# A change to a kernel

A Trainium2 kernel in raw Bass. Each change is traced through the code before it is run; then its result is given, and at the end why.

## The inputs

The reference program's inputs, by name, type and shape:

~~~text
L0_attn_x: float32 [16, 256, 128]
L0_attn_ln_g: float32 [128]
L0_attn_ln_b: float32 [128]
L0_attn_w_qkv: float32 [1024, 128]
L0_attn_w_out: float32 [128, 512]
L0_ffn_router_w: float32 [128, 8]
L0_ffn_router_b: float32 [8]
L0_ffn_sw1: float32 [128, 256]
L0_ffn_sb1: float32 [256]
L0_ffn_sw2: float32 [256, 128]
L0_ffn_sb2: float32 [128]
L0_ffn_rw1: float32 [8, 128, 256]
L0_ffn_rb1: float32 [8, 256]
L0_ffn_rw2: float32 [8, 256, 128]
L0_ffn_rb2: float32 [8, 128]
L1_attn_ln_w: float32 [128]
L1_attn_ln_b: float32 [128]
L1_attn_uv_w: float32 [640, 128]
L1_attn_uv_b: float32 [640]
L1_attn_gamma: float32 [2, 128]
L1_attn_beta: float32 [2, 128]
L1_attn_w: float32 [127]
L1_attn_o_w: float32 [128, 256]
L1_attn_o_b: float32 [128]
L1_ffn_gate_w: float32 [32, 128]
L1_ffn_gate_bias: float32 [32]
L1_ffn_expert_gate: float32 [32, 64, 128]
L1_ffn_expert_up: float32 [32, 64, 128]
L1_ffn_expert_down: float32 [32, 128, 64]
L1_ffn_shared_gate: float32 [128, 128]
L1_ffn_shared_up: float32 [128, 128]
L1_ffn_shared_down: float32 [128, 128]
~~~

## The kernel

This version passes the check below. Parts that the changes do not touch are left out, as marked.

~~~python
from contextlib import ExitStack
import numpy as np
import concourse.bass as bass
from concourse import mybir
F32 = mybir.dt.float32
F32R = mybir.dt.float32r
BF16 = mybir.dt.bfloat16
ALU = mybir.AluOpType
ACT = mybir.ActivationFunctionType
AX_X = mybir.AxisListType.X
P = 128
SEQS, SEQ, D = 16, 256, 128
# ... lines 13 to 15 left out
STEPS = SEQS // G
LAST = STEPS - 1
# ... lines 18 to 54 left out
        self.engine, self.met = engine, {}
# ... lines 56 to 59 left out
def two_layers(nc, A, out):
    pe, act, dve, pool, sp = nc.tensor, nc.scalar, nc.vector, nc.gpsimd, nc.sync
    with ExitStack() as ctx:
# ... lines 63 to 78 left out
        for name, whole in (("wqk", wqk_whole), ("wv", wv_whole), ("uvw", uvw_whole)):
# ... lines 80 to 181 left out
        scratch1 = nc.dram_tensor("scratch1", (E1, TOK), F32).ap()
# ... lines 183 to 197 left out
        def columns1(s):
            return yc[1 if s == LAST else 0]
# ... lines 200 to 211 left out
            "y0_turned", "z0_turned", "y1_turned", "z1_turned"))
        Y0_HIGH, Y0_LOW, Y1_COLS, Y1_HIGH, Y1_LOW = (event(n) for n in (
            "y0_high", "y0_low", "y1_cols", "y1_high", "y1_low"))
        Z0_HIGH, Z0_COLS, Z0_LOW, Z1_HIGH, Z1_COLS, Z1_LOW = (event(n) for n in (
            "z0_high", "z0_cols", "z0_low", "z1_high", "z1_cols", "z1_low"))
        WQK_SPLIT, WV_SPLIT, UVW_SPLIT = event("wqk_split"), event("wv_split"), event("uvw_split")
        PROJECTED, SWAPPED, STRAIGHT, TURNED_K, TURNED_Q, ROPED_K, ROPED = (event(n, PAIRS) for n in (
            "projected", "swapped", "straight", "turned_k", "turned_q", "roped_k", "roped"))
        VALUES, VALUE_ROWS = event("values", TILES), event("value_rows", TILES)
        SCORES, MAXIMA, INVERTED, WEIGHED, OUT_COLS = (event(n, UNITS) for n in (
            "scores", "maxima", "inverted", "weighed", "out_cols"))
        EXPS, TRANSPOSED, PT = (event(n, 2 * UNITS) for n in ("exps", "transposed", "pt"))
        DEN_TURNED, DEN_COPIED, NORMALISED = event("den_turned"), event("den_copied"), event("normalised", PAIRS)
        LOGITS0, LOGITS0_ROWS, LOGITS0_LESS, EXP0, WEIGHTS0, WEIGHTS0_TURNED, WT0 = (event(n) for n in (
            "logits0", "logits0_rows", "logits0_less", "exp0", "weights0", "weights0_turned", "wt0"))
        UP0, GELU, DOWN0 = (event(n, 2 * (E0 + 1)) for n in ("up0", "gelu", "down0"))
        WEIGHTED0, ADDED0 = event("weighted0", E0), event("added0", E0 - 2)
        ATTENTION_OUT, JOINED0 = event("attention_out"), event("joined0")
        LAY0, ROWS0, X1, X1S = event("lay0"), event("rows0"), event("x1"), event("x1s")
        LOGITS1, TANH1, WEIGHTS1, WEIGHTS1_TURNED, WT1 = (
            event(n) for n in ("logits1", "tanh1", "weights1", "weights1_turned", "wt1"))
        UV, UV_SILU, AFFINE, SWAPPED1, TURNED1, ROPED1 = (event(n, k) for n, k in (
            ("uv", 3), ("uv_silu", 3), ("affine", 2), ("swapped1", 2), ("turned1", 2), ("roped1", 2)))
        V1, V1_BIASED, V1_SILU, QK1, KERNEL1, KV1, GATED = (event(n, 2) for n in (
            "v1", "v1_biased", "v1_silu", "qk1", "kernel1", "kv1", "gated"))
        GATE, SILU, UP, HH_WEIGHED, DOWN = (event(n, CH1 + 1) for n in (
            "gate", "silu", "up", "hh_weighed", "down"))
        HH_POOL, HH_DVE = event("hh_pool", CH1 - 2), event("hh_dve", 2)
        GATED_OUT, LAY1, ROWS1, OUT_ROWS = event("gated_out"), event("lay1"), event("rows1"), event("out_rows")
        HIGH, LOW = event("high"), event("low", 13)
        DVE_OWN, POOL_OWN = Chain(semaphore("dve_own")), Chain(semaphore("pool_own"))
        def wb_layer0(k, s):
            return WB[k], 16 * (s + 1) + 64 * max(0, s - 1)
        def wb_layer1(n, s):
            return WB[n % RING], 16 * min(s + 2, STEPS) + 64 * s + 32 * (n // RING + 1)
        def hh_event(s, c):
            if c < 0:
                return HH_WEIGHED.at(s, 0)
            return HH_POOL.at(s, c) if c < CH1 - 2 else HH_DVE.at(s, c - (CH1 - 2))
        def spread(ap, dims):
            return bass.AP(tensor=ap.tensor, offset=ap.offset, ap=[list(ap.ap[0])] + [list(d) for d in dims])
        def seqs(ap):
            return ap.rearrange("p (g t) -> p g t", g=G)
        def table(rope, i):
            return spread(rope[:, i, :], [(0, G), (1, SEQ)])
        first_loads = ["cols", "wqk", "wv", "rope0", "rw0", "gw", "w1"]
        load_order = first_loads + [n for n in weights if n not in first_loads]
        def load(engine, name):
            t, src = weights[name]
            engine.dma_start(t[tuple(slice(None) for _ in t.shape)], src).then_inc(LOADED[name], 16)
        staged = [("sgu", 0)] + [(n, c) for n in ("eg", "eu") for c in range(0, CH1, 4)]
        SPLIT_RW0, SPLIT_W1, SPLIT_STAGED = 0, 1, 4
        def staging(n):
            name, c = staged[n]
            chunks = 2 if name == "sgu" else 4
            half = gu[:, n % 2, :].rearrange("p (c k) -> p c k", k=P)[:, 0:chunks, :]
            src = A["sgu"] if name == "sgu" else A[name][:, c:c + 4, :]
            parts = [sgu[:, part, :, :] if name == "sgu" else {"eg": eg, "eu": eu}[name][:, part, c:c + 4, :]
                     for part in range(2)]
            return half, src, parts
        def sp_program():
            w = Waits(sp)
            sp.dma_start(xin[:, 0, :, :], A["x"][0]).then_inc(*X[0].one)
            for n, name in enumerate(load_order):
                if n % 2 == 0:
                    load(sp, name)
            sp.dma_start(xin[:, 1, :, :], A["x"][1]).then_inc(*X[1].one)
            def stage(n):
                if n >= 2:
# ... lines 281 to 287 stand in the diff
                    w.wait_ge(*WT0.at(s))
                for k in range(RING):
                    w.wait_ge(*(wb_layer0(k, 0) if s == 1 else wb_layer1(RING + k, s - 2)) if s else (WB[k], 0))
                if s:
                    by_token = bass.AP(tensor=scratch0.tensor, offset=0, ap=[[1, P], [P, E0 * TILES]])
                    with nc.allow_non_contiguous_dma(reason="a weight of 4 bytes goes to each row"):
# ... lines 294 to 299 stand in the diff
                for k in range(RING):
                    if s == 1:
                        w.wait_ge(*WEIGHTED0.at(0, 2 * k + 1))
                    elif s:
                        w.wait_ge(*HH_WEIGHED.at(s - 2, 1 + 2 * (RING + k) + 1))
                    src = bass.AP(tensor=scratch0.tensor, offset=2 * k * TOK,
                                  ap=[[0, P], [TOK, 2], [1, TOK]])
                    sp.dma_start(wb[:, 2 * k:2 * k + 2, :], src).then_inc(WB[k], 16)
            def weights_layer1(s, n):
                k = n % RING
                if n == 0:
                    w.wait_ge(*WT1.at(s))
                    sp.dma_start(scratch1, wt1[:, :]).then_inc(*SCRATCH1.one)
                w.wait_ge(*SCRATCH1.at(s))
                if n >= RING:
                    w.wait_ge(*HH_WEIGHED.at(s, 1 + 2 * (n - RING) + 1))
                elif s < LAST:
                    w.wait_ge(*WEIGHTED0.at(s + 1, 2 * k + 1))
                else:
                    w.wait_ge(*HH_WEIGHED.at(s - 1, 1 + 2 * (RING + k) + 1))
                for par in range(2):
                    src = bass.AP(tensor=scratch1.tensor, offset=(4 * n + par) * TOK,
                                  ap=[[0, 64], [2 * TOK, 2], [1, TOK]])
                    sp.dma_start(wb[64 * par:64 * par + 64, 2 * k:2 * k + 2, :], src).then_inc(WB[k], 16)
            def denominators(s):
                w.wait_ge(*DEN_COPIED.at(s))
                w.wait_ge(*DEN_WIDE.at(s - 1))
                sp.dma_start(scratch2, wden).then_inc(*SCRATCH2.one)
                w.wait_ge(*SCRATCH2.at(s))
                if s == 1:
                    w.wait_ge(*Z1_TURNED.at(0))
                else:
                    w.wait_ge(*GATED.at(s - 1))
                w.wait_ge(*UVW_SPLIT.at(0))
                w.wait_ge(*HH_POOL.at(s - 2))
                w.wait_ge(*HH_DVE.at(s - 2))
                w.wait_ge(*OUT.at(s - 2))
                for par in range(2):
                    src = bass.AP(tensor=scratch2.tensor, offset=par * TOK,
                                  ap=[[0, 64], [2 * TOK, PAIRS], [1, TOK]])
                    sp.dma_start(wide[64 * par:64 * par + 64, :, :], src).then_inc(*DEN_WIDE.one)
            def output(s):
                w.wait_ge(*OUT_ROWS.at(s))
                sp.dma_start(out[s], orow[:, :, :]).then_inc(*OUT.one)
            for s in range(STEPS):
                if s == 0:
                    stage(0)
                    stage(1)
                    stage(2)
                    stage(3)
                    stage(4)
# ... lines 351 to 356 stand in the diff
                    stage(6)
                denominators(s)
                if s:
                    for n in range(RING):
                        weights_layer1(s - 1, n)
                if s + 2 < STEPS:
                    w.wait_ge(*X1.at(s))
                    sp.dma_start(xin[:, s % 2, :, :], A["x"][s + 2]).then_inc(*X[s % 2].one)
# ... lines 365 to 371 stand in the diff
            sp.wait_ge(*OUT.at(LAST))
        def pe_program():
            w = Waits(pe)
            freed = {}
            def take(k):
                if k in freed:
                    w.wait_ge(*freed[k])
            def turn_rows(src, k, done, emptied):
                take(k)
                for t in range(TILES):
                    m = pe.transpose(bank(k)[:, t * P:(t + 1) * P], src[:, t, :], ident[:, :])
                m.then_inc(*done.one)
                freed[k] = emptied
            def long_product(k, high, low, moving):
                pe.matmul(bank(k), high, moving[:, 0, :], start=True, stop=False)
                pe.matmul(bank(k), high, moving[:, 1, :], start=False, stop=False)
                return pe.matmul(bank(k), low, moving[:, 0, :], start=False, stop=True)
            def turn_y0(s, k):
                w.wait_ge(*Y0_ROWS.at(s))
                turn_rows(y0r, k, Y0_TURNED, Y0_LOW.at(s))
            def turn_z0(s, k):
                w.wait_ge(*Z0_ROWS.at(s))
                turn_rows(z0r, k, Z0_TURNED, Z0_LOW.at(s))
            def turn_y1(s, k):
                w.wait_ge(*Y1_ROWS.at(s))
                turn_rows(y1r, k, Y1_TURNED, Y1_COLS.at(s))
            def turn_z1(s, k):
                w.wait_ge(*Z1_ROWS.at(s))
                turn_rows(z1r, k, Z1_TURNED, Z1_LOW.at(s))
            def project(s, p, k):
                w.wait_ge(*WQK_SPLIT.at(0))
                w.wait_ge(*Z0_HIGH.at(s))
                take(k)
                for part in range(2):
                    pe.matmul(bank(k), wqk[:, part, p * P:(p + 1) * P], zc[:, 0, :], start=part == 0, stop=False)
                w.wait_ge(*Z0_LOW.at(s))
                pe.matmul(bank(k), wqk[:, 0, p * P:(p + 1) * P], zc[:, 1, :],
                          start=False, stop=True).then_inc(*PROJECTED.one)
                freed[k] = (ROPED if s else STRAIGHT).at(s, p)
            def values(s, t, k):
                w.wait_ge(*WV_SPLIT.at(0))
                take(k)
                for part in range(2):
                    pe.matmul(bank(k), zc[:, 0, t * P:(t + 1) * P], wv[:, part, :], start=part == 0, stop=False)
                pe.matmul(bank(k), zc[:, 1, t * P:(t + 1) * P], wv[:, 0, :],
                          start=False, stop=True).then_inc(*VALUES.one)
                freed[k] = VALUE_ROWS.at(s, t)
            def scores(s, u):
                p, g = u // G, u % G
                banks = [score_bank(u, par) for par in range(2)]
                for b in banks:
                    take(b)
                    pe.matmul(ps[:, b, P:3 * P], short_ident[:, :],
                              mask[:, :, :].rearrange("p q k -> p (q k)"), start=True, stop=False,
                              skip_group_check=True)
                w.wait_ge(*ROPED_K.at(s, p))
                w.wait_ge(*ROPED.at(s, p))
                for qt in range(2):
                    for par, b in enumerate(banks):
                        rows = slice(64 * par, 64 * par + 64)
                        q0 = g * SEQ + qt * P
                        m = pe.matmul(ps[:, b, qt * SEQ:(qt + 1) * SEQ], qr[rows, p, q0:q0 + P],
                                      kr[rows, p, g * SEQ:(g + 1) * SEQ], start=False, stop=True,
                                      skip_group_check=True)
                m.then_inc(*SCORES.one)
                for par, b in enumerate(banks):
                    freed[b] = EXPS.at(s, 2 * u + par)
            def turn(s, u, par):
                k = TURN_BANKS[par]
                w.wait_ge(*EXPS.at(s, 2 * u + par))
# ... lines 442 to 612 left out
            def attention(s):
                first, second = s == 0, s == 1
                if first:
# ... lines 616 to 618 left out
                for u in range(UNITS):
                    if u and (second or s > 1 and u > 2):
                        weigh(s, u - 1)
                    turn(s, u, 0)
                    if u and first or u == 2 and s > 1:
# ... lines 624 to 633 left out
                    if u == 0 and second:
                        rows0(0, score_bank(0, 1))
                    if u == 5 and first:
                        turn_weights0(s, score_bank(5, 1))
                    if u == 4 and second:
                        turn_z1(0, score_bank(4, 1))
                    if u == 5 and second:
                        uv(0, 2, 0, 3)
                    if u == 6 and second:
                        uv(0, 0, 1, 4)
                        v1(0, 0, 5)
                    if u == 6 and not second:
                        up0_half(s, E0, 0)
                    if u == 7 and not second:
                        up0_half(s, E0, 1)
                if second:
# ... lines 650 to 655 left out
                if second:
# ... lines 657 to 659 left out
            def experts0(s):
                x, n, more = s - 1, s + 1, s < LAST
# ... lines 662 to 740 left out
            def experts1(s):
                x, n, more = s - 1, s + 1, s < LAST
# ... lines 743 to 817 left out
            up1(LAST, -1)
            up1(LAST, 0)
            down1(LAST, -1)
            up1(LAST, 1)
            gated_out(LAST)
            up1(LAST, 2)
            for c in range(CH1):
                down1(LAST, c)
                if c + 3 < CH1:
                    up1(LAST, c + 3)
            rows1(LAST, 4)
        def act_program():
# ... lines 830 to 848 left out
            def y1_high(s):
                w.wait_ge(*Y1_COLS.at(s))
                if s < LAST:
# ... lines 852 to 885 left out
            def exp0(s):
                w.wait_ge(*LOGITS0_LESS.at(s))
                act.activation(pr0[:, :, :], lg0[:, :, :], ACT.Exp).then_inc(*EXP0.one)
# ... lines 889 to 901 left out
                act.activation(hid[:, n % 4, :], bank(UPS0[n % 2]), ACT.Gelu,
                               bias=cols[:, C_B1 + 2 * e + c:C_B1 + 2 * e + c + 1],
                               scale=1.0).then_inc(*GELU.one)
            def lay1(s):
                w.wait_ge(*DOWN.at(s))
                act.activation(lay[:, :], bank(ACC), ACT.Identity, bias=cols[:, C_OB:C_OB + 1],
                               scale=1.0).then_inc(*LAY1.one)
            def normalise(layer, twice, s, dst, src, done):
                w.wait_ge(*SHIFT[layer].at(s))
                for t in range(TILES):
                    m = act.activation(dst[:, t, :], src[:, t, :], ACT.Identity,
                                       bias=shift[:, layer, twice, t:t + 1],
                                       scale=rstd[:, layer, twice, t:t + 1])
                m.then_inc(*done.one)
            def y0_rows(s):
                if s > 1:
                    w.wait_ge(*ADDED0.at(s - 1))
                normalise(0, 0, s, y0r, xin[:, s % 2, :, :], Y0_ROWS)
            def z0_rows(s):
                w.wait_ge(*X1S.at(s - 2))
                normalise(0, 1, s, z0r, xin[:, s % 2, :, :], Z0_ROWS)
            def y1_rows(s):
                normalise(1, 0, s, y1r, x1, Y1_ROWS)
            def z1_rows(s):
                w.wait_ge(*NORMALISED.at(s))
                normalise(1, 1, s, z1r, x1, Z1_ROWS)
            def tanh1(s, k):
                w.wait_ge(*LOGITS1.at(s))
                act.activation(er1[:, :], bank(k)[:, 0:TILES * E1], ACT.Tanh, scale=0.5).then_inc(*TANH1.one)
            def wt1_copy(s, k):
                w.wait_ge(*WEIGHTS1_TURNED.at(s))
                w.wait_ge(*SCRATCH1.at(s - 1))
                copy(wt1[:, :], bank(k)[0:E1, :], WT1)
            def uv_silu(s, c, i, dst, k):
                w.wait_ge(*UV.at(s, i))
                if s == 0 and c == 2:
                    w.wait_ge(*LOW.at(0, SPLIT_STAGED + len(staged) - 1))
                elif s == 0:
                    w.wait_ge(*WEIGHED.at(1, 6 + c))
                act.activation(dst, bank(k), ACT.Silu, bias=cols[:, C_UVB + c:C_UVB + c + 1],
                               scale=1.0).then_inc(*UV_SILU.one)
            def affine1(s):
                w.wait_ge(*UV_SILU.at(s, 0))
                w.wait_ge(*QK1.at(s - 1))
                if s == 0:
                    w.wait_ge(*V1_BIASED.at(0))
                for i in range(2):
                    act.activation(affine(s, i), bs[:, :], ACT.Identity, bias=cols[:, C_BETA + i:C_BETA + i + 1],
                                   scale=cols[:, C_GAMMA + i:C_GAMMA + i + 1]).then_inc(*AFFINE.one)
            def v1_silu(s, h):
                w.wait_ge(*V1_BIASED.at(s, h))
                act.activation(vrow[h][:, :, :], vrow[h][:, :, :], ACT.Silu).then_inc(*V1_SILU.one)
            def silu(s, c):
                w.wait_ge(*GATE.at(s, c + 1))
                if c >= 2:
                    w.wait_ge(*hh_event(s, c - 3))
                else:
                    if s < LAST:
                        w.wait_ge(*NORMALISED.at(s + 1))
                    if s:
                        w.wait_ge(*hh_event(s - 1, (14, 15, 13)[c + 1]))
                act.activation(sgl[:, (c + 1) % 3, :], bank(UPS1[2 * ((c + 1) % 2)]), ACT.Silu).then_inc(*SILU.one)
            def attention(s):
                first, second = s == 0, s == 1
                if first or second:
                    exps(s, 0, 0)
                    exps(s, 0, 1)
                for u in range(1, UNITS):
# ... lines 970 to 976 stand in the diff
                    if u == 6 and first:
                        wt0_copy(s, score_bank(5, 1))
                    if u == 5 and second:
                        z1_cols(0, score_bank(4, 1))
                    exps(s, u, 1)
                    if u == 2 and s > 1:
                        out_cols(s, 0)
                    if u == 3 and second:
                        z1_rows(0)
                if second:
                    uv_silu(0, 2, 0, bs[:, :], 3)
                    out_cols(s, 6)
                    uv_silu(0, 0, 1, ut[0][0], 4)
                    v1_silu(0, 0)
                    out_cols(s, 7)
                    denominators(s, 6)
                    uv_silu(0, 1, 2, ut[0][1], 0)
                    v1_silu(0, 1)
                    gelu(s, E0)
                    gelu_half(s, 0, 0)
                else:
                    gelu_half(s, E0, 0)
                    out_cols(s, 6)
                    gelu_half(s, E0, 1)
                    gelu_half(s, 0, 0)
                    out_cols(s, 7)
                    denominators(s, 6)
                gelu_half(s, 0, 1)
                if second:
                    affine1(0)
            def experts0(s):
                x, n, more = s - 1, s + 1, s < LAST
                if more:
                    z0_rows(n)
                gelu(s, 1)
                if more:
                    z0_cols(n, 3)
                gelu(s, 2)
                gelu(s, 3)
                if s > 1:
                    wt1_copy(x, 6)
                gelu(s, 4)
                gelu(s, 5)
                if s == 0:
                    y0_rows(n)
                gelu(s, 6)
                if more:
                    value_rows(n, 0, 3)
                if s == 0:
                    y0_high(n, 6)
                gelu(s, 7)
                if more:
                    value_rows(n, 1, 6 if s else 3)
                    value_rows(n, 2, 3 if s else 2)
                if more:
                    value_rows(n, 3, 6 if s else 3)
            def experts0_and_chain1(s):
                x, n = s - 1, s + 1
                y1_rows(x)
                gelu(s, 1)
                y1_cols(x, 3)
                z0_rows(n)
                gelu(s, 2)
                y1_high(x)
                tanh1(x, 3)
                gelu(s, 3)
                z0_cols(n, 6)
                gelu(s, 4)
                gelu(s, 5)
                gelu(s, 6)
                value_rows(n, 0, 3)
                gelu(s, 7)
                value_rows(n, 1, 3)
                value_rows(n, 2, 3)
                value_rows(n, 3, 3)
                wt1_copy(x, 3)
            def experts1(s):
                x, n, more = s - 1, s + 1, s < LAST
                silu(x, -1)
                silu(x, 0)
                if more:
                    y0_rows(n)
                silu(x, 1)
                if more:
                    y0_high(n, 3)
                silu(x, 2)
                z1_rows(s)
                silu(x, 3)
                z1_cols(s, 6)
                silu(x, 4)
                y1_rows(s)
                silu(x, 5)
                uv_silu(s, 2, 0, bs[:, :], 3)
                affine1(s)
                y1_cols(s, 6)
                silu(x, 6)
                uv_silu(s, 0, 1, ut[s][0], 2)
                uv_silu(s, 1, 2, ut[s][1], 3)
                silu(x, 7)
                tanh1(s, 2)
                silu(x, 8)
                v1_silu(s, 0)
                silu(x, 9)
                v1_silu(s, 1)
                if not more:
                    y1_high(s)
                for c in range(10, 15):
                    silu(x, c)
                if not more:
                    wt1_copy(s, 6)
                silu(x, 15)
# ... lines 1088 to 1093 stand in the diff
            act.activation(short_ident[:, :], ident[:, :], ACT.Identity).then_inc(*SHORT_IDENT.one)
            z0_rows(0)
            y0_rows(0)
            z0_cols(0, 6)
            y0_high(0, 7)
            for t, k in enumerate((4, 5, 4, 5)):
                value_rows(0, t, k)
            for s in range(STEPS):
                attention(s)
                if s == 1:
                    experts0_and_chain1(s)
                else:
                    experts0(s)
                if s:
                    experts1(s)
            for c in range(-1, CH1):
                silu(LAST, c)
            lay1(LAST)
        def dve_program():
            w = Waits(dve)
            def own(instruction):
                instruction.then_inc(*DVE_OWN.one())
                w.wait_ge(*DVE_OWN.last())
            def variance(layer, src):
                for t in range(TILES):
                    m = dve.bn_stats(stats[:, layer, t, :], src[:, t, :])
                own(m)
                for t in range(TILES):
                    m = dve.bn_aggr(mv[:, layer, t, :], stats[:, layer, t, :])
                own(m)
                dve.tensor_scalar(ve[:, layer, 0, :], mv[:, layer, :, 1], EPS, None, ALU.add)
                dve.tensor_scalar(ve[:, layer, 1, :], mv[:, layer, :, 1], 1.0 + EPS, EPS * EPS,
                                  ALU.mult, ALU.add).then_inc(*VARIANCE[layer].one)
            def variance0(s):
                w.wait_ge(*X[s % 2].at(s // 2))
                variance(0, xin[:, s % 2, :, :])
            def variance1(s):
                w.wait_ge(*X1.at(s))
                variance(1, x1)
            def shifts(layer, s):
                w.wait_ge(*RSTD[layer].at(s))
                mean = mv[:, layer, :, 0]
                dve.scalar_tensor_tensor(
                    out=shift[:, layer, :, :], in0=spread(mean, [(0, 2), (2, TILES)]), scalar=-1.0,
                    in1=rstd[:, layer, :, :], op0=ALU.mult, op1=ALU.mult).then_inc(*SHIFT[layer].one)
            def y0_low(s, k):
                w.wait_ge(*Y0_HIGH.at(s))
                dve.tensor_tensor(columns0(s)[:, 1, :], bank(k), columns0(s)[:, 0, :].bitcast(F32),
                                  ALU.subtract).then_inc(*Y0_LOW.one)
            def z0_low(s, k):
                w.wait_ge(*Z0_COLS.at(s))
                dve.tensor_tensor(zc[:, 1, :], bank(k), zc[:, 0, :].bitcast(F32), ALU.subtract).then_inc(*Z0_LOW.one)
            def z1_low(s, k):
                w.wait_ge(*Z1_COLS.at(s))
                dve.tensor_tensor(zc[:, 1, :], bank(k), zc[:, 0, :].bitcast(F32), ALU.subtract).then_inc(*Z1_LOW.one)
            def split_wqk():
                w.wait_ge(LOADED["wqk"], 16)
                own(dve.tensor_copy(wqk[:, 0, :], wqk_whole))
                dve.tensor_tensor(wqk[:, 1, :], wqk_whole, wqk[:, 0, :].bitcast(F32),
                                  ALU.subtract).then_inc(*WQK_SPLIT.one)
            def y1_low(s):
                w.wait_ge(*Y1_HIGH.at(s))
                dve.tensor_tensor(columns1(s)[:, 1, :], y1f[s], columns1(s)[:, 0, :].bitcast(F32),
                                  ALU.subtract).then_inc(*Y1_LOW.one)
            def rope_in(s, p, k):
                h = p % 2
                w.wait_ge(LOADED["rope0"], 16)
                w.wait_ge(*PROJECTED.at(s, p))
                w.wait_ge(*(ROPED.at(s, p - 2) if p >= 2 else KV1.at(s - 2)))
# ... lines 1163 to 1176 left out
            def maxima(s, u):
                first, second = score_bank(u, 0), score_bank(u, 1)
                w.wait_ge(*SCORES.at(s, u))
                w.wait_ge(*(EXPS.at(s, 2 * (u - 3) + 1) if u >= 3 else EXPS.at(s - 1)))
                parts = [(first, 0, 2)] if second == first + 1 else [(first, 0, 1), (second, 1, 1)]
# ... lines 1182 to 1230 left out
            def route0_weights(s):
                w.wait_ge(*EXP0.at(s))
                w.wait_ge(*SCRATCH0.at(s - 1))
                own(dve.tensor_reduce(sm0[:, :], pr0[:, :, :], AX_X, ALU.add))
                own(dve.reciprocal(mx0[:, :], sm0[:, :]))
                own(dve.tensor_tensor(pr0[:, :, :], pr0[:, :, :], spread(mx0[:, :], [(1, TILES), (0, E0)]),
                                      ALU.mult))
                dve.scalar_tensor_tensor(
                    out=wr0[:, :, :].rearrange("p e t -> p t e"), in0=mr0[:, :, :], scalar=TAKEN, in1=pr0[:, :, :],
                    op0=ALU.is_equal, op1=ALU.mult).then_inc(*WEIGHTS0.one)
# ... lines 1241 to 1270 left out
            def out_rows(s, k):
# ... lines 1272 to 1274 left out
                w.wait_ge(*GATED.at(min(s + 1, LAST)))
# ... lines 1276 to 1318 left out
            def v1_bias(s, h, k):
                w.wait_ge(LOADED["vb"], 16)
                w.wait_ge(*V1.at(s, h))
                w.wait_ge(*ROPED_K.at(min(s + 1, LAST)))
                dve.tensor_tensor(vrow[h][:, :, :], bank(k).rearrange("p (t e) -> p t e", e=GE),
                                  spread(vb[:, :], [(0, 2), (1, GE)]), ALU.add).then_inc(*V1_BIASED.one)
            def rope1_add(s, i):
                w.wait_ge(LOADED["rope1"], 16)
                own(dve.tensor_tensor(seqs(affine(s, i)), seqs(affine(s, i)), table(rope1, 0), ALU.mult))
                w.wait_ge(*TURNED1.at(s, i))
                dve.tensor_tensor(qa1[:, i, :], affine(s, i), qs1[:, i, :], ALU.add).then_inc(*ROPED1.one)
            r = relb[:, :, :]
            flipped = bass.AP(tensor=r.tensor, offset=r.offset + SEQ - 1,
                              ap=[list(r.ap[0]), [SEQ, 2], [-1, SEQ]])
            def kernel1(s, g, k):
                w.wait_ge(LOADED["relb"], 16)
                w.wait_ge(*QK1.at(s, g))
                own(dve.scalar_tensor_tensor(
                    out=kk[s][:, g, :, :], in0=bank(k).rearrange("p (j i) -> p j i", i=SEQ),
                    scalar=float(D) ** -0.5, in1=flipped, op0=ALU.mult, op1=ALU.add))
                dve.scalar_tensor_tensor(
                    out=kk[s][:, g, :, :], in0=kk[s][:, g, :, :], scalar=0.0, in1=kk[s][:, g, :, :],
                    op0=ALU.max, op1=ALU.mult).then_inc(*KERNEL1.one)
            def gate1(s, g, k):
                w.wait_ge(*KV1.at(s, g))
                w.wait_ge(*UV_SILU.at(s, 2))
                if s == 0:
                    w.wait_ge(*LOGITS1.at(0))
                    w.wait_ge(*Y1_LOW.at(0))
                for ec in range(2):
                    m = dve.tensor_tensor(
                        gu[:, ec, g * SEQ:(g + 1) * SEQ], bank(k)[:, ec * SEQ:(ec + 1) * SEQ],
                        ut[s][ec][:, g * SEQ:(g + 1) * SEQ], ALU.mult)
                m.then_inc(*GATED.one)
            def weighted(s, c):
                h, k = (c + 1) % len(hh), UPS1[2 * ((c + 1) % 2) + 1]
                w.wait_ge(*UP.at(s, c + 1))
                if c < 0:
                    w.wait_ge(*DOWN.at(s - 1))
                    w.wait_ge(*SILU.at(s, 0))
                    dve.tensor_tensor(hh[h], bank(k), sgl[:, 0, :], ALU.mult).then_inc(*HH_WEIGHED.one)
                    return
                if c >= 5:
                    w.wait_ge(*DOWN.at(s, c - 5))
                w.wait_ge(*wb_layer1(c // 2, s))
                dve.tensor_tensor(hh[h], bank(k), wb[:, c % (2 * RING), :], ALU.mult).then_inc(*HH_WEIGHED.one)
                if c >= CH1 - 2:
                    w.wait_ge(*SILU.at(s, c + 1))
                    w.wait_ge(*HH_WEIGHED.at(s, c + 1))
                    dve.tensor_tensor(hh[h], hh[h], sgl[:, (c + 1) % 3, :], ALU.mult).then_inc(*HH_DVE.one)
            def split_high(high, whole):
                dve.tensor_copy(high, whole).then_inc(*HIGH.one)
            def attention(s):
                first, second = s == 0, s == 1
                if first:
                    maxima(s, 0)
                    maxima(s, 1)
                    route0_logits(0, 6)
                    rope_out(s, 1, 3)
                    rope_in(s, 3, 1)
                for u in range(UNITS):
                    pt_copy(s, u, 0)
                    pt_copy(s, u, 1)
                    if u < UNITS - 2:
                        maxima(s, u + 2)
                    if u == 0 and s > 1:
                        out_rows(s - 2, 1)
                    invert(s, u)
                    if u == 0 and second:
                        x1_rows(0, score_bank(0, 1))
# ... lines 1389 to 1395 stand in the diff
                    if u == 2 and first:
                        route0_less(s)
                    if u == 4 and first:
                        route0_weights(s)
                    if u == 5 and first:
                        variance0(1)
                    if u == 4 and second:
                        z1_low(0, score_bank(4, 1))
                    if u == 6 and second:
                        v1_bias(0, 0, 5)
                if second:
                    v1_bias(0, 1, 2)
                    variance0(2)
                if first:
                    shifts(0, 1)
            def experts0(s):
                x, n, first, more = s - 1, s + 1, s == 0, s < LAST
                if s > 1:
                    route1_mask(x)
                    route1_top(x)
                    route1_weights(x)
                if more:
                    z0_low(n, 3)
                weigh0(s, 0)
                if more:
                    rope_in(n, 0, 2)
                weigh0(s, 1)
                if more:
                    rope_in(n, 1, 3)
                    rope_out(n, 0, 2)
                weigh0(s, 2)
                if more:
                    rope_in(n, 2, 6)
                    rope_out(n, 1, 3)
                weigh0(s, 3)
                if more:
                    rope_in(n, 3, 2)
                    rope_out(n, 2, 6)
                weigh0(s, 4)
                if more:
                    rope_out(n, 3, 2)
                if first:
                    y0_low(n, 6)
                weigh0(s, 5)
                weigh0(s, 6)
                if first:
                    route0_logits(n, 6)
                    route0_top(n)
                    route0_less(n)
                join0(s)
                if first:
                    maxima(n, 0)
                weigh0(s, 7)
                lay0(s)
                if first:
                    maxima(n, 1)
            def experts0_and_chain1(s):
                x, n = s - 1, s + 1
                swap1(x, 0)
                swap1(x, 1)
                shifts(0, n)
                rope1_add(x, 0)
                rope1_add(x, 1)
                weigh0(s, 0)
                kernel1(x, 0, 6)
                kernel1(x, 1, 2)
                weigh0(s, 1)
                y1_low(x)
# ... lines 1464 to 1472 left out
                route1_top(x)
                weigh0(s, 4)
                rope_in(n, 1, 2)
                rope_out(n, 0, 6)
                route1_weights(x)
                rope_out(n, 1, 2)
                weigh0(s, 5)
                rope_in(n, 2, 6)
                weigh0(s, 6)
                rope_in(n, 3, 2)
                rope_out(n, 2, 6)
                join0(s)
                weigh0(s, 7)
                lay0(s)
                rope_out(n, 3, 2)
            def experts1(s):
                x, n, more = s - 1, s + 1, s < LAST
                weighted(x, -1)
                x1_rows(s, 6)
                weighted(x, 0)
                variance1(s)
                weighted(x, 1)
                if more:
                    y0_low(n, 3)
                weighted(x, 2)
                shifts(1, s)
                weighted(x, 3)
                z1_low(s, 6)
                weighted(x, 4)
                if more:
                    route0_logits(n, 2)
                if s + 2 < STEPS:
                    variance0(s + 2)
                weighted(x, 5)
                weighted(x, 6)
                if s + 2 < STEPS:
                    shifts(0, s + 2)
                swap1(s, 0)
                swap1(s, 1)
                weighted(x, 7)
                v1_bias(s, 0, 6)
                rope1_add(s, 0)
                weighted(x, 8)
                v1_bias(s, 1, 3)
                rope1_add(s, 1)
                weighted(x, 9)
                route1_scores(s)
                weighted(x, 10)
                kernel1(s, 0, 6)
                kernel1(s, 1, 2)
                route1_groups(s)
                weighted(x, 11)
                if more:
                    route0_top(n)
                    route0_less(n)
                else:
                    route1_mask(s)
                weighted(x, 12)
                gate1(s, 0, 3)
                gate1(s, 1, 6)
                if not more:
                    route1_top(s)
                weighted(x, 13)
                if not more:
                    route1_weights(s)
                weighted(x, 14)
                if more:
                    maxima(n, 0)
                weighted(x, 15)
# ... lines 1542 to 1547 stand in the diff
            split_wqk()
            z0_low(0, 6)
            rope_in(0, 0, 2)
            rope_in(0, 1, 3)
            y0_low(0, 7)
            rope_out(0, 0, 2)
            dve.wait_ge(LOADED["rw0"], 16)
            split_high(rw0[:, 0, :], rw0_whole[:, :])
            rope_in(0, 2, 0)
            for s in range(STEPS):
                attention(s)
                if s == 1:
                    experts0_and_chain1(s)
                else:
                    experts0(s)
                if s:
                    experts1(s)
            out_rows(LAST - 1, 1)
            for c in range(-1, CH1):
                weighted(LAST, c)
            out_rows(LAST, 4)
        def pool_program():
            w = Waits(pool)
            def own(instruction):
                instruction.then_inc(*POOL_OWN.one())
                w.wait_ge(*POOL_OWN.last())
            def constants():
                own(pool.memset(ident[:, :], 0.0))
                pool.affine_select(out=ident[:, :], in_=ident[:, :], compare_op=ALU.not_equal, fill=1.0,
                                   base=0, pattern=[[-1, P]], channel_multiplier=1).then_inc(*IDENT.one)
                pool.memset(half_power[:, :, :], -0.5)
                own(pool.memset(mask[:, :, :], 0.0))
                for qt, sign in enumerate((1, -1)):
                    m = pool.affine_select(out=mask[:, qt, :], in_=mask[:, qt, :], compare_op=ALU.is_ge,
                                           fill=MASKED, base=0, pattern=[[-sign, P]],
                                           channel_multiplier=sign)
                m.then_inc(*CONSTANTS.one)
            def power(layer, s):
                w.wait_ge(*VARIANCE[layer].at(s))
                pool.tensor_tensor(rstd[:, layer, :, :], ve[:, layer, :, :], half_power[:, :, :],
                                   ALU.pow).then_inc(*RSTD[layer].one)
            def rope_turn(s, p):
                h = p % 2
                w.wait_ge(LOADED["rope0"], 16)
                w.wait_ge(*SWAPPED.at(s, p))
                w.wait_ge(*SCORES.at(s - 1))
                pool.tensor_tensor(seqs(kr[:, p, :]), seqs(qks[:, h, :]), table(rope0, 1),
                                   ALU.mult).then_inc(*TURNED_K.one)
                pool.tensor_tensor(seqs(qr[:, p, :]), seqs(qks[:, h, :]), table(rope0, 3),
                                   ALU.mult).then_inc(*TURNED_Q.one)
            def normalise(s, p):
                w.wait_ge(*DEN_WIDE.at(s))
                w.wait_ge(*OUT_COLS.at(s))
                pool.tensor_tensor(atc[:, p, :], atc[:, p, :], wide[:, p, :], ALU.mult).then_inc(*NORMALISED.one)
            def add0(s, e):
                w.wait_ge(*WEIGHTED0.at(s, e))
                if e > 1:
                    w.wait_ge(*ADDED0.at(s, e - 2))
                pool.tensor_tensor(acc0, acc0, out0[s][e % 2], ALU.add).then_inc(*ADDED0.one)
            def gate_hidden(s, c):
                h = (c + 1) % len(hh)
                w.wait_ge(*HH_WEIGHED.at(s, c + 1))
                w.wait_ge(*SILU.at(s, c + 1))
                pool.tensor_tensor(hh[h], hh[h], sgl[:, (c + 1) % 3, :], ALU.mult).then_inc(*HH_POOL.one)
            def rope1_turn(s, i):
                w.wait_ge(LOADED["rope1"], 16)
                w.wait_ge(*SWAPPED1.at(s, i))
                pool.tensor_tensor(seqs(qs1[:, i, :]), seqs(qs1[:, i, :]), table(rope1, 1),
                                   ALU.mult).then_inc(*TURNED1.one)
# ... lines 1617 to 1673 left out
            def experts0(s):
                n, more = s + 1, s < LAST
# ... lines 1676 to 1732 left out
            def experts1(s):
# ... lines 1734 to 1746 left out
                if s < LAST:
# ... lines 1748 to 1763 left out
            shortcut(LAST)
            for c in range(CH1 - 2):
                gate_hidden(LAST, c)
# ... lines 1767 to 1815 left out
    two = lambda a: t(a).reshape(CH1, 2 * HID1, D).transpose(2, 0, 1)
# ... lines 1817 to 1852 left out
~~~

## The check

Each version is built for the chip and then run in the instruction-level simulator with its race detector on. The run must end, and the outputs must be finite and agree with the reference within bounds. A version can fail by a data race, a semaphore race, a deadlock, NaN or inf, wrong values, a read of memory that it has not written, or a refusal by the build. The simulator fills memory that was never written with NaN and refuses most reads of bytes that still belong to an earlier tile.

## Change 1, to the kernel above

~~~diff
--- before.py
+++ after.py
@@ -281,7 +281,7 @@
                     w.wait_ge(*LOW.at(0, SPLIT_STAGED + n - 2))
                 half, src, _ = staging(n)
                 sp.dma_start(half, src).then_inc(STAGED[n % 2], 16)
-            def weights_layer0(s):
+            def weights_layer0_out(s):
                 if s:
                     w.wait_ge(*WEIGHTS0.at(s))
                 else:
@@ -294,6 +294,7 @@
                         sp.dma_start(by_token, wr0[:, :, :].rearrange("p e t -> p (e t)")).then_inc(*SCRATCH0.one)
                 else:
                     sp.dma_start(scratch0, wt0[:, :]).then_inc(*SCRATCH0.one)
+            def weights_layer0(s):
                 w.wait_ge(*SCRATCH0.at(s))
                 if s == 0:
                     w.wait_ge(*LOW.at(0, SPLIT_W1 + 2))
@@ -351,6 +352,9 @@
                 if s == 1:
                     stage(7)
                     stage(8)
+                weights_layer0_out(s)
+                if s > 1:
+                    output(s - 2)
                 weights_layer0(s)
                 if s == 0:
                     stage(5)
@@ -365,7 +369,7 @@
                 if s:
                     for n in range(RING, 2 * RING):
                         weights_layer1(s - 1, n)
-                    output(s - 1)
+            output(LAST - 1)
             for n in range(2 * RING):
                 weights_layer1(LAST, n)
             output(LAST)
@@ -970,7 +974,7 @@
                     exps(s, u, 0)
                     if u > 2 or u == 2 and s < 2:
                         out_cols(s, u - 2)
-                    if u == 1 and not first:
+                    if u == 1 and second:
                         exp0(s)
                     if u == 4 and first:
                         exp0(s)
@@ -1088,6 +1092,7 @@
                 if more:
                     y1_high(s)
                     exps(n, 0, 0)
+                    exp0(n)
                     exps(n, 0, 1)
                 lay1(x)
             w.wait_ge(*IDENT.at(0))
@@ -1389,7 +1394,7 @@
                         variance1(0)
                     if u == 2 and second:
                         shifts(1, 0)
-                    if u == 1 and not first:
+                    if u == 1 and second:
                         route0_weights(s)
                     if u == 1 and first:
                         route0_top(s)
@@ -1542,6 +1547,7 @@
                 y1_low(s)
                 if more:
                     maxima(n, 1)
+                    route0_weights(n)
             dve.wait_ge(*CONSTANTS.at(0))
             variance0(0)
             shifts(0, 0)
~~~

### Trace

1. Hunks in order.
 - SP: `weights_layer0(s)` is cut in two. `weights_layer0_out` keeps the waits and the write of `scratch0`; `weights_layer0` keeps the `SCRATCH0` wait and the `wb` loads.
 - SP loop: calls out(s), then `output(s - 2)` for s > 1, then the loads.
 - SP tail: `output(s - 1)` leaves the loop and `output(LAST - 1)` follows it.
 - ACT attention: `exp0(s)` at u = 1 only for s = 1.
 - ACT experts1: `exp0(n)` between the two `exps(n, 0, ·)`, touching `lg0`, `pr0`, EXP0.
 - DVE attention: `route0_weights(s)` at u = 1 only for s = 1.
 - DVE experts1: `route0_weights(n)` after `maxima(n, 1)`, touching `pr0`, `sm0`, `mx0`, `mr0`, `wr0`, WEIGHTS0.

2. Counts. TOK is 512 (one fp32 bank), so G = 2, STEPS = 8, LAST = 7. `output` runs for 0 to 5 in trips 2 to 7, then 6 after the loop, then 7: eight outputs, in order. `exp0` and `route0_weights` run for s = 0 at u = 4, s = 1 at u = 1, and n = 2 to 7 from experts1(1) to experts1(6) under `if more`. Each index appears once per engine, in ascending order, so EXP0 and WEIGHTS0 thresholds keep their meaning.

3. Does the new `exp0(n)` read a finished `lg0`? It waits `LOGITS0_LESS.at(n)`. DVE runs `route0_less(n)` after `weighted(x, 11)`, still in experts1(n-1). ACT reaches `exp0(n)` after `exps(n, 0, 0)`, whose maxima come after `weighted(x, 14)`. The producer is earlier and needs nothing from this `exp0`.

4. Can `exp0(n)` overwrite `pr0` while DVE still uses index n-1? For n = 2, `route0_weights(1)` is in attention(1), and `route0_less(2)` is in experts1(1). For n = 5, weights(4) closes experts1(3) and less(5) comes in experts1(4). Many `own` completions and cross-engine waits lie between, and the DVE queue is strict FIFO in the Trainium skill's PSUM page. The LESS wait therefore comes after the old readers.

5. Is `mr0` valid at the new place? `route0_top(n)` precedes `route0_less(n)` after `weighted(x, 11)`, and the next top is in the following experts1, after weights(n). The body of top is left out, but its position against the moved reader is printed.

6. Is `wr0` rewritten while its DMA reads it? `w.wait_ge(*SCRATCH0.at(s - 1))` travels with `route0_weights`; for n = 2 it is SCRATCH0.at(1), issued in SP trip 1. It closes that hazard.

7. Could the DVE wait on that SCRATCH0 stall for ever? SP out(1) waits WEIGHTS0.at(1), from attention(1), and WB thresholds of `wb_layer0(k, 0)`, issued in trip 0. For s = 4, `wb_layer1(RING + k, 2)` needs 16·4 + 64·2 + 64: layer-0 loads 0 to 3 and layer-1 loads through step 2, all issued by trip 3. No later SP call is needed. The same threshold shows every old reader of `scratch0` finished before it is rewritten.

8. Does ACT or DVE close a cycle at the end of experts1? ACT: `y1_high`, `exps(n,0,0)`, `exp0(n)`, `exps(n,0,1)`, `lay1(x)`. DVE: `maxima(n,0)`, `weighted(x, 15)`, `y1_low(s)`, `maxima(n,1)`, `route0_weights(n)`. DVE needs EXP0(n), which ACT gives after Y1_HIGH and MAXIMA(n,0); `exp0` needs an older LESS. Nothing printed in that ACT stretch waits on WEIGHTS0.

9. Does `output(s - 2)` ahead of the loads deadlock? It needs `out_rows(s - 2, 1)`, at u = 0 of attention(s). Formerly WEIGHTS0(s) came from u = 1, behind that same `out_rows`, so the loads were already downstream of it. Now WEIGHTS0(s) is earlier still. For s = 2, `out_rows(0)` waits GATED.at(1), from experts1(1), whose layer-1 weights SP issues in trip 1. Lines 1272 to 1274 are left out.

10. Do other users of OUT still find it? `denominators(s)` waits `OUT.at(s - 2)`; trip s now issues that output first, for s = 7 output(5). That wait also keeps one OUT DMA in flight until the next: output(6) comes after OUT(5) is met. Output(7) follows `OUT_ROWS.at(7)`, in the printed order as before.

11. Relative to the old SP order, only the `scratch0` write now precedes `output(s - 2)`; one touches `wr0`/`scratch0`, the other `orow`/`out`. No operand, shape or bank changes. Trip 0 keeps stage(0) to stage(4), then the write from `wt0`, then `SCRATCH0.at(0)`.

12. Could `pr0` or `wr0` share bytes with something live at the end of experts1? The allocations are left out. The printed lines give both their own names, and nothing shows sharing.

13. Weighing: no printed line leaves an access unordered or a wait unfed. The riskiest new access is the early write of `wr0`, closed by `SCRATCH0.at(s - 1)`; next is `pr0`, closed by `LOGITS0_LESS.at(s)`. The forecast is a pass.

Verdict before the run: it passes the check (chance of passing: 88 in 100).

### Result

The version passed the check. It also gave the right result on a Trainium2 chip.

## Why change 1 passed

A near version failed with a data race:

~~~text
RaceCondition: Single-core race (core 0)
WRITE(scratch1) without proper synchronization with prior op READ(scratch1) that updates s_wb3 to 560, but this WRITE only waited on s_wb3 >= 544. Both are SDMA packets (numbered per (queue, engine) ring, over the whole run, in the order their producers registered them): prior is packets on HWDGE queue of SP (qSPDynamicHW) engines 0,1,2,3,4,5,6,7,8,9,10,11,12,13,14,15 (#214 on engine 0); current is packets on HWDGE queue of SP (qSPDynamicHW) engines 0,1,2,3,4,5,6,7,8,9,10,11,12,13,14,15 (#216 on engine 0): the two DMAs spray these bytes over their engines differently (or the simulator does not [cut]
[cut]
~~~

From that version to this one:

~~~diff
--- before.py
+++ after.py
@@ -370,7 +370,7 @@
                     for n in range(RING, 2 * RING):
                         weights_layer1(s - 1, n)
+            output(LAST - 1)
             for n in range(2 * RING):
                 weights_layer1(LAST, n)
-            output(LAST - 1)
             output(LAST)
             sp.wait_ge(*OUT.at(LAST))
~~~

The easiest place to break is `output(LAST - 1)` after the loop. Its `w.wait_ge(*OUT_ROWS.at(s))` is what lets SP rewrite `scratch1` in `weights_layer1(LAST, 0)`.

That write's own wait is only `WT1.at(7)`; the SP wait just before it in the near version, `HH_WEIGHED.at(6, 8)`, comes from `weighted(6, 7)` and also reaches only 544. Printed DVE order puts `route1_weights(7)` before `weighted(6, 14)`, the first wait for the last `WB[3]` loads: 16·8 + 64·6 + 32·2 = 576. So WT1 carries only the threshold of n = 3, 544.

`out_rows(LAST - 1, 1)` follows `weighted(6, 15)` on DVE, so OUT_ROWS of step 6 implies 576. In earlier trips with s > 1, `weights_layer0_out(s)` protects the rewrite by waiting for `wb_layer1(RING + k, s - 2)` directly, and `weights_layer0(s)` does so again through `HH_WEIGHED.at(s - 2, 1 + 2 * (RING + k) + 1)`; LAST has no later such trip. The original kernel had `output(s - 1)` in trip 7, equally ahead.

The near version put `output(LAST - 1)` behind the loads. Its message fits exactly: the write "only waited on s_wb3 >= 544", the prior read updates it to 560. That read is the first (par 0) load of n = 7 in step 6, since 544 + 16 = 560. The deciding rule is in the code and the message; the DMA page adds that one queue does not order two DMAs, only the completion semaphore does. The near version on a chip: not run.

The trace in hindsight. The forecast was right. Steps 3 to 7 closed the moved `exp0` and `route0_weights`, and step 11 correctly found that only the `scratch0` write changes place against `output(s - 2)`. The recounts hold: eight outputs, 64 + 128 + 64 = 256 for s = 4, `exp0` for 2 to 7 from experts1(1) to experts1(6).

The trace never tested the rewrite of `scratch1` at LAST, so it missed that `output(LAST - 1)` also orders it; steps 10 and 13 name other lines. Step 9 leaned partly on the left-out body of `out_rows`, and step 12 on left-out allocations. The result settles both for this run.

To carry over. When a blocking output moves among DMAs on one queue, list the later writes that its wait protects by implication, and recount the semaphore value each reaches without it, above all in the last step, where the loop's other waits are absent.
